# A change to a kernel

A Trainium2 kernel in raw Bass for eight cores. Each change is traced through the code before it is run; then its result is given, and at the end why.

## The inputs

From the reference program:

~~~python
kernel_name = 'mk_seq_postln_d1_jaxref_1024_eec7fc'
def setup_inputs(seed: int = 0):
    np.random.seed(seed)
    _w = jnp.asarray
    def _L0_attn_setup():
        import jax, jax.numpy as jnp
        import numpy as np
        B, T, C = (2, 2048, 1024)
        N_HEAD = 16
        HEAD_DIM = C // N_HEAD
        ATTN_MODE = 'local'
        LOCAL_ATTN_CTX = 256
        def build_mask(n, attn_mode, local_attn_ctx):
            i = jnp.arange(n)[:, None]
            j = jnp.arange(n)[None, :]
            causal = j <= i
            if attn_mode == 'all':
                return causal
            if attn_mode == 'local':
                return causal & (j >= i - local_attn_ctx)
            if attn_mode == 'strided':
                return causal & (j % local_attn_ctx == 0)
            raise ValueError(attn_mode)
        key = jax.random.key(seed)
        k1, k2, k3 = jax.random.split(key, 3)
        s = 0.02
        return {'x': jax.random.normal(k1, (B, T, C), dtype=jnp.float32), 'W_attn': jax.random.normal(k2, (C, 3 * C), dtype=jnp.float32) * s, 'b_attn': jnp.zeros((3 * C,), dtype=jnp.float32), 'W_proj': jax.random.normal(k3, (C, C), dtype=jnp.float32) * s, 'b_proj': jnp.zeros((C,), dtype=jnp.float32)}
    _L0_attn_in = _L0_attn_setup()
    def _L0_ffn_setup():
        import jax, jax.numpy as jnp
        import numpy as np
        LN_EPS = 1e-12
        key = jax.random.key(seed)
        ks = jax.random.split(key, 8)
        B, S, H, I, E = (4, 2048, 1024, 4096, 8)
        sH = 1.0 / np.sqrt(H)
        sI = 1.0 / np.sqrt(I)
        return {'hidden_states': jax.random.normal(ks[0], (B, S, H), dtype=jnp.float32), 'Wr': jax.random.uniform(ks[1], (E, H), jnp.float32, -sH, sH), 'W1': jax.random.uniform(ks[2], (E, H, I), jnp.float32, -sH, sH), 'b1': jax.random.uniform(ks[3], (E, I), jnp.float32, -sH, sH), 'Wo': jax.random.uniform(ks[4], (I, H), jnp.float32, -sI, sI), 'bo': jax.random.uniform(ks[5], (H,), jnp.float32, -sI, sI), 'gamma': jnp.ones((H,), jnp.float32), 'beta': jnp.zeros((H,), jnp.float32)}
    _L0_ffn_in = _L0_ffn_setup()
    _d = {
        "L0_attn_x": _L0_attn_in["x"],
        "L0_attn_W_attn": _L0_attn_in["W_attn"],
        "L0_attn_b_attn": _L0_attn_in["b_attn"],
        "L0_attn_W_proj": _L0_attn_in["W_proj"],
        "L0_attn_b_proj": _L0_attn_in["b_proj"],
        "L0_ffn_Wr": _L0_ffn_in["Wr"],
        "L0_ffn_W1": _L0_ffn_in["W1"],
        "L0_ffn_b1": _L0_ffn_in["b1"],
        "L0_ffn_Wo": _L0_ffn_in["Wo"],
        "L0_ffn_bo": _L0_ffn_in["bo"],
        "L0_ffn_gamma": _L0_ffn_in["gamma"],
        "L0_ffn_beta": _L0_ffn_in["beta"],
    }
    _x0 = _d["L0_attn_x"]
    _d["L0_attn_x"] = jax.random.normal(jax.random.fold_in(jax.random.key(seed), 1), (2, 8192, 1024), dtype=_x0.dtype)
    del _x0
    return _d
~~~

## The kernel

This version passes the check below. Parts that the changes do not touch are left out, as marked.

~~~python
import numpy as np
import ml_dtypes
from contextlib import ExitStack
import concourse.bass as bass
import concourse.mybir as mybir
from concourse.bass import IndirectOffsetOnAxis
from concourse.bass_utils import run_bass_kernel_spmd
F32 = mybir.dt.float32
BF16 = mybir.dt.bfloat16
U32 = mybir.dt.uint32
I32 = mybir.dt.int32
AF = mybir.ActivationFunctionType
ALU = mybir.AluOpType
AX = mybir.AxisListType
NCORES = 8
B, T, C = 2, 8192, 1024
TCORE = 2048
HALO = 256
NTT = 16
NTQ = 18
NH, HD = 16, 64
W3 = 384
FF = 4096
NE = 8
NP = 23
NJ = 24
BANK = 32768
BIG = 65536.0
NKC = 8
NEG = -1.0e30
NSL = 8
EPS1 = 1e-5
EPS2 = 1e-12
CHUNKS = [list(range(4 * c2, min(4 * c2 + 4, NTQ))) for c2 in range(5)]
def qtiles(ch):
    return [2, 3] if ch == 0 else CHUNKS[ch]
def build_program():
    nc = bass.Bass("TRN2", target_bir_lowering=False)
    d_x = nc.dram_tensor("x_ext", [NTQ * 128, C], F32, kind="ExternalInput").ap()
    d_wa = nc.dram_tensor("w_attn", [C, 3 * C], F32, kind="ExternalInput").ap()
    d_ba = nc.dram_tensor("b_attn", [3 * C], F32, kind="ExternalInput").ap()
    d_wp = nc.dram_tensor("w_proj", [C, C], F32, kind="ExternalInput").ap()
    d_bp = nc.dram_tensor("b_proj", [C], F32, kind="ExternalInput").ap()
    d_wrt = nc.dram_tensor("wr_t", [C, NE], F32, kind="ExternalInput").ap()
    d_w = nc.dram_tensor("w_all", [NE + 1, 8, 128, 4096], F32, kind="ExternalInput").ap()
    d_b1 = nc.dram_tensor("b1_rows", [NE, 4, 128, 1024], F32, kind="ExternalInput").ap()
    d_bo = nc.dram_tensor("bo", [C], F32, kind="ExternalInput").ap()
    d_gam = nc.dram_tensor("gamma", [C], F32, kind="ExternalInput").ap()
    d_bet = nc.dram_tensor("beta", [C], F32, kind="ExternalInput").ap()
    d_msk = nc.dram_tensor("masks", [3, 128, W3], F32, kind="ExternalInput").ap()
    d_out = nc.dram_tensor("out", [TCORE, C], F32, kind="ExternalOutput").ap()
    d_x1 = nc.dram_tensor("x1_scratch", [TCORE, C], F32, kind="Internal").ap()
    d_idx = nc.dram_tensor("idx_scratch", [TCORE], F32, kind="Internal").ap()
    d_wb = nc.dram_tensor("w_bf", [NE + 1, 8, 128, 4096], BF16, kind="Internal").ap()
    d_xg = nc.dram_tensor("xg_scratch", [NP * 128, C], BF16, kind="Internal").ap()
    d_h = nc.dram_tensor("h_scratch", [NP * 128, FF], BF16, kind="Internal").ap()
# ... lines 57 to 60 left out
    row_f32 = np.concatenate([
        np.arange(NE), 128 * np.arange(1, 16), np.tril(np.ones((NE, NE))).reshape(-1),
        np.arange(NJ), 128 * np.arange(8)]).astype(np.float32)
    lane_f32 = (np.arange(128) + BIG).astype(np.float32)[:, None]
    cst = nc.inline_tensor(np.concatenate([np.tile(row_f32[None, :], (128, 1)), lane_f32], 1),
                           "cst_f32").ap()
    ident_f32 = nc.inline_tensor(np.eye(128, dtype=np.float32), "ident_f32").ap()
    st = ExitStack()
    sb = lambda name, shape, dt: st.enter_context(nc.sbuf_tensor(name, shape, dt))
    sem = lambda name: st.enter_context(nc.semaphore(name))
# ... lines 71 to 74 left out
    t_wrt = sb("wrt", [128, NKC * NE], F32)
# ... lines 76 to 84 left out
    q_wb = sem("q_wb")
# ... lines 86 to 115 left out
    SETUP = 16 * 11
    GSETUP = 16 * 5
    WSEM = 16 * NKC
    a_st = ExitStack()
    asb = lambda name, shape, dt: a_st.enter_context(nc.sbuf_tensor(name, shape, dt))
# ... lines 121 to 148 left out
    aps = lambda name, shape, dt: a_st.enter_context(nc.psum_tensor(name, shape, dt))
# ... lines 150 to 154 left out
    def row(sl):
        return stream[:, (sl % NSL) * C:(sl % NSL + 1) * C]
    def bcast_src(dap, off, n):
        return bass.AP(dap.tensor, off, [[0, 128], [1, n]])
    def n_x(tq):
        return 16 * (tq // 6 + 1)
    def n_group(tt, g):
        return 4 * tt + g + 1
    def n_head(tt, g, h):
        return 16 * tt + 4 * g + h + 1
    def n_trb(tt, g, sub):
        return 9 * tt + 2 * g + sub + 1
# ... lines 167 to 171 left out
        for kc in range(NKC):
# ... lines 173 to 192 left out
    def attn_gpsimd(e):
# ... lines 194 to 197 left out
        for q_w, off in ((q_wk, C), (q_wv, 2 * C), (q_wq, 0)):
# ... lines 199 to 201 left out
        for kc in range(NKC):
            e.dma_start(t_wpb[:, kc * C:(kc + 1) * C],
                        d_wp[kc * 128:(kc + 1) * 128, :]).then_inc(q_wsetup, 16)
        for x in range(NE + 1):
            for c in range(8):
                e.dma_start(d_wb[x, c].rearrange("p (k i) -> (p k) i", i=2048),
                            d_w[x, c].rearrange("p (k i) -> (p k) i", i=2048)).then_inc(q_wb, 16)
# ... lines 209 to 213 left out
        e.wait_ge(q_wb, 16 * 8 * (NE + 1))
    def attn_scalar(e):
        e.wait_ge(q_setup, SETUP)
        for ch, tiles in enumerate(CHUNKS):
            wc = len(tiles) * 128
            qoff = 256 if ch == 0 else 0
            for tq in tiles:
                e.wait_ge(q_x[tq % 6], n_x(tq))
                if tq >= 2:
                    e.wait_ge(s_trp, tq - 1)
                e.copy(t_xc[:, (tq % 2) * C:(tq % 2 + 1) * C], row(tq)).then_inc(s_cast, 1)
            s0 = tiles[0] % NSL
            for fc in range(NKC):
                if fc % 4 == 0:
                    e.wait_ge(s_kmm, NKC * ch + fc + 4)
                kdst = (t_kring[:].rearrange("p (s c) -> p s c", s=NSL)
                        [:, s0:s0 + len(tiles), fc * 128:(fc + 1) * 128])
                ksrc = p_sc4[fc % 4][:, 0:wc].rearrange("p (t c) -> p t c", c=128)
                e.activation(kdst, ksrc, AF.Identity,
                             bias=t_bqk[:, 8 + fc:9 + fc]).then_inc(s_kev, 1)
            e.wait_ge(s_bqs, 1)
            for fc in range(NKC):
                if fc % 4 == 0:
                    e.wait_ge(s_qmm, NKC * ch + fc + 4)
                e.activation(t_q4[:, fc * 512 + qoff:fc * 512 + wc],
                             p_sc4[fc % 4][:, qoff:wc], AF.Identity, scale=0.125,
                             bias=t_bqs[:, fc:fc + 1]).then_inc(s_qev, 1)
            for tq in qtiles(ch):
                tt = tq - 2
                for g in range(4):
                    e.wait_ge(s_mask, n_head(tt, g, 3))
                    if n_group(tt, g) > 2:
                        e.wait_ge(s_red, n_group(tt, g) - 2)
                        e.wait_ge(s_pt, 2 * (n_group(tt, g) - 2))
                    e.activation(t_prob[:, (g % 2) * 4 * W3:(g % 2 + 1) * 4 * W3],
                                 t_scf[:], AF.Exp).then_inc(s_exp, 1)
                e.wait_ge(s_ln, 8 * tt + 7)
                e.activation(t_stat[:, 4:5], t_stat[:, 3:4], AF.Ln).then_inc(s_rs, 1)
                e.wait_ge(s_rs, 2 * tt + 1)
                e.activation(t_stat[:, 5:6], t_stat[:, 4:5], AF.Exp,
                             scale=-0.5).then_inc(s_rs, 1)
# ... lines 255 to 387 left out
        for kc in range(NKC):
# ... lines 389 to 503 left out
    cursor = [18944]
    def at(name, shape, dt):
        t = nc.alloc_sbuf_tensor_at(name, shape, dt, offset=cursor[0])
        cursor[0] += -(-shape[1] * (2 if dt == BF16 else 4) // 32) * 32
        return t
    t_cst = at("cst", [128, 120], F32)
    t_ustr = at("ustrict", [128, 128], BF16)
    t_ones = at("ones", [128, 128], BF16)
    t_bo = at("bo_bc", [128, C], F32)
    t_gam = at("gam_bc", [128, C], F32)
    t_bet = at("bet_bc", [128, C], F32)
# ... lines 515 to 518 left out
    k_row = t_cst[:, 111:119]
    k_p = t_cst[:, 119:120]
    t_xg = at("xg", [128, 2 * C], BF16)
    t_xgT = at("xgT", [128, 2 * C], BF16)
# ... lines 523 to 535 left out
    t_pr = at("pr", [128, NJ * NE], F32)
    t_ej = at("ej", [128, NJ], F32)
    t_chg = at("chg", [128, NJ], F32)
    t_wr = at("wrow", [128, NJ], F32)
    t_br = at("brow", [128, NJ], F32)
    t_miss = at("miss", [128, NJ], F32)
    t_wi = at("wi", [128, 8 * NP], I32)
    t_bi = at("bi", [128, 4 * NP], I32)
    t_hst = at("hst", [128, 2 * FF], BF16)
    t_stat2 = at("stat2", [128, 2 * 32], F32)
    t_wo = at("wo", [128, BANK], BF16)
    first = cursor[0]
    t_bank = at("bank", [128, BANK], BF16)
    t_b1 = at("b1row", [128, FF], F32)
    cursor[0] = first
    t_hg = at("hg", [128, 2 * FF], BF16)
    t_hT = at("hT", [128, 2 * FF], BF16)
# ... lines 553 to 558 left out
    ps_st = ExitStack()
    p2 = [ps_st.enter_context(nc.psum_tensor(f"p2_{i}", [128, 1024], F32)) for i in range(4)]
    p_h = [p2[i][:] for i in range(3)]
    p_t = p2[3][:, 0:512].bitcast(BF16)
# ... lines 563 to 566 left out
    q_vec = sem("q_vec")
    q_idl = sem("q_idl")
    q_xb = [sem(f"q_xb{i}") for i in range(8)]
    q_sc = [sem(f"q_sc{i}") for i in range(8)]
    q_w = [sem(f"q_w{i}") for i in range(8)]
    q_b = [sem(f"q_b{c}") for c in range(4)]
    q_w0 = [sem(f"q_w0_{i}") for i in range(8)]
    q_b0 = [sem(f"q_b0_{c}") for c in range(4)]
    q_wo = sem("q_wo")
    q_gx = [sem("q_gx0"), sem("q_gx1")]
    q_hs = [sem("q_hs0"), sem("q_hs1")]
# ... lines 578 to 583 left out
    s_tb = sem("s_tb")
    s_xt = sem("s_xt")
    s_xe = sem("s_xe")
    s_hm = sem("s_hm")
    s_bias = sem("s_bias")
    s_gel = sem("s_gel")
# ... lines 590 to 598 left out
    NTAB = 18
    def run(i):
        return t_bank[:, i * 4096:(i + 1) * 4096]
    def b1(c):
        return t_b1[:, c * 1024:(c + 1) * 1024]
    def je(ap):
        return ap.rearrange("p (j e) -> p j e", e=NE)
    def je_row(ap):
        return ap.rearrange("p e -> p () e").broadcast_to([128, NJ, NE])
    def je_col(ap):
        return ap.rearrange("p j -> p j ()").broadcast_to([128, NJ, NE])
    def ffn_sync(e):
        e.dma_start(t_idx[:], bass.AP(d_idx.tensor, 0, [[1, 128], [128, NTT]]),
                    allow_slow_non_contiguous=True).then_inc(q_idl, 16)
        for i in range(8):
            e.dma_start(run(i), d_wb[0, i]).then_inc(q_w0[i], 16)
            if i % 2 == 1:
                e.dma_start(b1(i // 2), d_b1[0, i // 2]).then_inc(q_b0[i // 2], 16)
        for j in range(NP):
            if j >= 2:
                e.wait_ge(s_xt, j - 1)
            else:
                for t in range(8):
                    e.wait_ge(q_sc[t], 32)
            e.dma_start(t_xg[:, (j % 2) * C:(j % 2 + 1) * C],
                        d_xg[j * 128:(j + 1) * 128, :]).then_inc(q_gx[j % 2], 16)
            if j == 4:
                for i in range(8):
                    e.dma_start(t_wo[:, i * 4096:(i + 1) * 4096],
                                d_wb[NE, i]).then_inc(q_wo, 16)
            if j >= 1:
                e.wait_ge(s_gel, 4 * j)
                e.dma_start(d_h[(j - 1) * 128:j * 128, :],
                            t_hst[:, ((j - 1) % 2) * FF:((j - 1) % 2 + 1) * FF]
                            ).then_inc(q_hs[(j - 1) % 2], 16)
        e.wait_ge(s_gel, 4 * NP)
        e.dma_start(d_h[(NP - 1) * 128:NP * 128, :], t_hst[:, 0:FF]).then_inc(q_hs[0], 16)
        e.wait_ge(s_hm, 8 * NP)
        e.wait_ge(s_bias, 4 * NP)
        for tt in range(NTT):
            if tt >= 2:
                e.wait_ge(s_xa, 2 * tt - 2)
            e.dma_start(t_x1[:, (tt % 2) * C:(tt % 2 + 1) * C],
                        d_x1[tt * 128:(tt + 1) * 128, :]).then_inc(q_x1[tt % 2], 16)
            if tt >= 1:
                e.wait_ge(s_of, tt)
                e.dma_start(d_out[(tt - 1) * 128:tt * 128, :],
                            t_o[:, ((tt - 1) % 2) * C:((tt - 1) % 2 + 1) * C]
                            ).then_inc(q_o[(tt - 1) % 2], 16)
        e.wait_ge(s_of, NTT)
        e.dma_start(d_out[(NTT - 1) * 128:NTT * 128, :], t_o[:, C:2 * C]).then_inc(q_o[1], 16)
        e.wait_ge(q_o[0], 16 * 8)
        e.wait_ge(q_o[1], 16 * 8)
    def bound(e, name, top):
        r = e.alloc_register(name)
        e.reg_mov(r, top)
        return e.snap(r)
    def ffn_gpsimd(e):
        h_top = bound(e, "h_top", NP * 128 - 1)
        w_top = bound(e, "w_top", NE * 1024 - 1)
        b_top = bound(e, "b_top", NE * 512 - 1)
        for t in range(8):
            e.dma_start(t_hst[:, t * C:(t + 1) * C],
                        d_x1[t * 128:(t + 1) * 128, :]).then_inc(q_xb[t], 16)
        for t in range(NTT):
            if t == 0:
                e.wait_ge(s_tb, 10)
            e.wait_ge(q_xb[t % 8], 16 * (t // 8 + 1))
            e.indirect_dma_start(
                d_xg, IndirectOffsetOnAxis(ap=t_sloti[:, t:t + 1], axis=0),
                t_hst[:, (t % 8) * C:(t % 8 + 1) * C], None,
                bounds_check=h_top, oob_is_err=False).then_inc(q_sc[t % 8], 16)
            if t < 8:
                e.wait_ge(q_sc[t], 16)
                e.dma_start(t_hst[:, t * C:(t + 1) * C],
                            d_x1[(t + 8) * 128:(t + 9) * 128, :]).then_inc(q_xb[t], 16)
        e.wait_ge(s_tb, NTAB)
        w_rows = d_wb.rearrange("e i p k -> (e i p) k")
        b_rows = d_b1.rearrange("e c p k -> (e c p) k")
        for j in range(NP - 1):
            for i in range(8):
                e.wait_ge(s_hm, 8 * j + i + 1)
                e.indirect_dma_start(
                    run(i), None, w_rows,
                    IndirectOffsetOnAxis(ap=t_wi[:, i * NP + j:i * NP + j + 1], axis=0),
                    bounds_check=w_top, oob_is_err=False).then_inc(q_w[i], 16)
                if i % 2 == 1:
                    c = i // 2
                    e.wait_ge(s_bias, 4 * j + c + 1)
                    e.indirect_dma_start(
                        b1(c), None, b_rows,
                        IndirectOffsetOnAxis(ap=t_bi[:, c * NP + j:c * NP + j + 1], axis=0),
                        bounds_check=b_top, oob_is_err=False).then_inc(q_b[c], 16)
        e.wait_ge(s_hm, 8 * NP)
        e.wait_ge(s_bias, 4 * NP)
        e.wait_ge(q_vec, 16 * 3)
        e.wait_ge(q_hs[0], 16 * 12)
        e.wait_ge(q_hs[1], 16 * 11)
        for tt in range(-1, NTT):
            k = tt + 1
            if k < NTT:
                if k >= 2:
                    e.wait_ge(s_ht, 4 * (k - 1))
                e.indirect_dma_start(
                    t_hg[:, (k % 2) * FF:(k % 2 + 1) * FF], None,
                    d_h, IndirectOffsetOnAxis(ap=t_sloti[:, k:k + 1], axis=0),
                    bounds_check=h_top, oob_is_err=False).then_inc(q_hg[k % 2], 16)
            if tt < 0:
                continue
            x0 = (tt % 2) * C
            e.wait_ge(q_x1[tt % 2], 16 * (tt // 2 + 1))
            if tt >= 2:
                e.wait_ge(s_v, 11 * (tt - 1))
            e.tensor_tensor(t_xbo[:, x0:x0 + C], t_x1[:, x0:x0 + C], t_bo[:],
                            op=ALU.add).then_inc(s_xa, 1)
            e.tensor_tensor(t_xbe[:, x0:x0 + C], t_x1[:, x0:x0 + C], t_bet[:],
                            op=ALU.add).then_inc(s_xa, 1)
    def ffn_tensor(e):
        e.wait_ge(q_cst, 16 * 4)
        e.wait_ge(s_oh, 2)
        e.matmul(p_rank[:, 0:17 * NE], t_ustr[:], t_oh[:], start=True, stop=False)
        for t in range(NTT):
            nb = 16 - t
            mm = e.matmul(p_rank[:, (t + 1) * NE:17 * NE].rearrange("p (b e) -> p b e", e=NE),
                          t_ones[:],
                          t_oh[:, t * NE:(t + 1) * NE].rearrange("p e -> p () e")
                          .broadcast_to([128, nb, NE]),
                          start=False, stop=(t == NTT - 1))
        mm.then_inc(s_rkm, 1)
        e.wait_ge(q_gx[0], 16)
        ffn_transpose(e, 0)
        for j in range(NP):
            e.wait_ge(s_xe, j + 1)
            for c in range(4):
                g = 4 * j + c
                if g >= 3:
                    e.wait_ge(s_gel, g - 2)
                for half in range(2):
                    i = 2 * c + half
                    if j == 0:
                        e.wait_ge(q_w0[i], 16)
                    else:
                        e.wait_ge(q_w[i], 16 * j)
                    for kc in range(NKC):
                        mm = e.matmul(
                            p_h[g % 3][:, half * 512:(half + 1) * 512],
                            t_xgT[:, (j % 2) * C + kc * 128:(j % 2) * C + (kc + 1) * 128],
                            t_bank[:, i * 4096 + kc * 512:i * 4096 + (kc + 1) * 512],
                            start=(kc == 0), stop=(kc == NKC - 1))
                    mm.then_inc(s_hm, 1)
                if c == 1 and j + 1 < NP:
                    e.wait_ge(q_gx[(j + 1) % 2], 16 * ((j + 1) // 2 + 1))
                    ffn_transpose(e, j + 1)
        e.wait_ge(q_wo, 16 * 8)
        e.wait_ge(s_gel, 4 * NP)
        e.wait_ge(s_xe, NP)
        ffn_h_transpose(e, 0)
        for tt in range(NTT):
            if tt + 1 < NTT:
                ffn_h_transpose(e, tt + 1)
            for i in range(4):
                e.wait_ge(s_he[i], tt + 1)
            if tt >= 2:
                e.wait_ge(s_v, 11 * (tt - 2) + 1)
            for half in range(2):
                for ic in range(32):
                    mm = e.matmul(p_y[tt % 2][:, half * 512:(half + 1) * 512],
                                  t_hT[:, (tt % 2) * FF + ic * 128:(tt % 2) * FF + (ic + 1) * 128],
                                  t_wo[:, ic * 1024 + half * 512:ic * 1024 + (half + 1) * 512],
                                  start=(ic == 0), stop=(ic == 31))
            mm.then_inc(s_ym, 1)
    def ffn_transpose(e, j):
        if j >= 1:
            e.wait_ge(s_xe, j)
        for kc in range(NKC):
            mm = e.transpose(p_t[:, kc * 128:(kc + 1) * 128],
                             t_xg[:, (j % 2) * C + kc * 128:(j % 2) * C + (kc + 1) * 128],
                             t_identb[:])
        mm.then_inc(s_xt, 1)
    def ffn_h_transpose(e, tt):
        e.wait_ge(q_hg[tt % 2], 16 * (tt // 2 + 1))
        for i in range(4):
            if tt >= 1:
                e.wait_ge(s_he[i], tt)
            for kc in range(NKC):
                c0 = (tt % 2) * FF + i * 1024 + kc * 128
                mm = e.transpose(p_ht[i][:, kc * 128:(kc + 1) * 128], t_hg[:, c0:c0 + 128],
                                 t_identb[:])
            mm.then_inc(s_ht, 1)
    def ffn_scalar(e):
# ... lines 789 to 792 left out
        e.dma_start(t_bo[:], bcast_src(d_bo, 0, C)).then_inc(q_vec, 16)
        e.dma_start(t_gam[:], bcast_src(d_gam, 0, C)).then_inc(q_vec, 16)
        e.dma_start(t_bet[:], bcast_src(d_bet, 0, C)).then_inc(q_vec, 16)
        e.wait_ge(s_xt, 1)
        e.copy(t_xgT[:, 0:C], p_t).then_inc(s_xe, 1)
        for j in range(NP):
            for c in range(4):
                g = 4 * j + c
                if c == 2 and j + 1 < NP:
                    k = j + 1
                    e.wait_ge(s_xt, k + 1)
                    if k >= 2:
                        e.wait_ge(s_hm, 8 * (k - 1))
                    e.copy(t_xgT[:, (k % 2) * C:(k % 2 + 1) * C], p_t).then_inc(s_xe, 1)
                e.wait_ge(s_bias, g + 1)
                if c == 0 and j >= 2:
                    e.wait_ge(q_hs[j % 2], 16 * (j // 2))
                h0 = (j % 2) * FF + c * 1024
                e.activation(t_hst[:, h0:h0 + 1024], p_h[g % 3], AF.Gelu).then_inc(s_gel, 1)
# ... lines 812 to 841 left out
    def ffn_vector(e):
# ... lines 843 to 857 left out
        for j in range(NP):
            for c in range(4):
                g = 4 * j + c
                if j == 0:
                    e.wait_ge(q_b0[c], 16)
                else:
                    e.wait_ge(q_b[c], 16 * j)
                e.wait_ge(s_hm, 8 * j + 2 * c + 2)
                e.tensor_tensor(p_h[g % 3], p_h[g % 3], b1(c), op=ALU.add).then_inc(s_bias, 1)
        e.wait_ge(q_vec, 16 * 3)
        for i in range(2, 4):
            e.wait_ge(s_ht, i + 1)
# ... lines 870 to 912 left out
    def ffn_tables(e):
# ... lines 914 to 950 left out
        e.tensor_tensor(t_chg[:, 0:NP], t_ej[:, 1:NJ], t_ej[:, 0:NP],
                        op=ALU.subtract).then_inc(s_tb, 1)
        e.wait_ge(s_tb, 13)
        e.tensor_scalar(t_miss[:, 0:NP], t_chg[:, 0:NP], -BIG, k_p, op0=ALU.mult,
                        op1=ALU.add).then_inc(s_tb, 1)
        e.wait_ge(s_tb, 14)
        e.scalar_tensor_tensor(t_wr[:, 0:NP], t_ej[:, 1:NJ], 1024.0, t_miss[:, 0:NP],
                               op0=ALU.mult, op1=ALU.add).then_inc(s_tb, 1)
        e.scalar_tensor_tensor(t_br[:, 0:NP], t_ej[:, 1:NJ], 512.0, t_miss[:, 0:NP],
                               op0=ALU.mult, op1=ALU.add).then_inc(s_tb, 1)
        e.wait_ge(s_tb, 16)
        e.tensor_tensor(t_wi[:].rearrange("p (i j) -> p i j", j=NP),
                        t_wr[:, 0:NP].rearrange("p j -> p () j").broadcast_to([128, 8, NP]),
                        k_row.rearrange("p i -> p i ()").broadcast_to([128, 8, NP]),
                        op=ALU.add).then_inc(s_tb, 1)
        e.tensor_tensor(t_bi[:].rearrange("p (i j) -> p i j", j=NP),
                        t_br[:, 0:NP].rearrange("p j -> p () j").broadcast_to([128, 4, NP]),
                        k_row[:, 0:4].rearrange("p i -> p i ()").broadcast_to([128, 4, NP]),
                        op=ALU.add).then_inc(s_tb, 1)
        e.wait_ge(s_tb, NTAB)
    with nc.Block() as block:
        block.sync(ffn_sync)
# ... lines 973 to 979 left out
_NC_CACHE = {}
def _get_nc():
    if "nc" not in _NC_CACHE:
        _NC_CACHE["nc"] = build_program()
    return _NC_CACHE["nc"]
def _build_masks(seq0):
    p = np.arange(128)[:, None]
    f = np.arange(W3)[None, :]
    out = np.zeros((3, 128, W3), dtype=np.float32)
    for v in range(3):
        tt = v if v < 2 else 2
        allowed = (f >= p) & (f <= p + 256)
        if v < 2:
            kseq = seq0 - 256 + tt * 128 + f
            allowed = allowed & (kseq >= 0)
        out[v] = np.where(allowed, 0.0, NEG)
    return out
def kernel(L0_attn_x, L0_attn_W_attn, L0_attn_b_attn, L0_attn_W_proj, L0_attn_b_proj,
# ... lines 998 to 1004 left out
    wrt = np.ascontiguousarray(np.asarray(L0_ffn_Wr, dtype=np.float32).T)
    w_all = np.empty((NE + 1, 8, 128, 4096), dtype=np.float32)
    w_all[:NE] = (np.asarray(L0_ffn_W1, dtype=np.float32).reshape(NE, 8, 128, 8, 512)
                  .transpose(0, 3, 2, 1, 4).reshape(NE, 8, 128, 4096))
    w_all[NE] = (np.asarray(L0_ffn_Wo, dtype=np.float32).reshape(8, 4, 128, 1024)
                 .transpose(0, 2, 1, 3).reshape(8, 128, 4096))
    b1 = np.repeat(np.asarray(L0_ffn_b1, dtype=np.float32).reshape(NE, 4, 1, 1024), 128, axis=2)
    bo = np.ascontiguousarray(np.asarray(L0_ffn_bo, dtype=np.float32))
    gam = np.ascontiguousarray(np.asarray(L0_ffn_gamma, dtype=np.float32))
    bet = np.ascontiguousarray(np.asarray(L0_ffn_beta, dtype=np.float32))
    in_maps = []
    for c in range(NCORES):
# ... lines 1017 to 1023 left out
        in_maps.append({
            "x_ext": xe, "w_attn": wa, "b_attn": ba, "w_proj": wp, "b_proj": bp,
            "wr_t": wrt, "w_all": w_all, "b1_rows": b1, "bo": bo, "gamma": gam,
# ... lines 1027 to 1033 left out
~~~

## The check

Each version is built for the chip and then run in the instruction-level simulator with its race detector on. The run must end, and the outputs must be finite and agree with the reference within bounds. A version can fail by a data race, a semaphore race, a deadlock, NaN or inf, wrong values, a read of memory that it has not written, or a refusal by the build. The simulator fills memory that was never written with NaN and refuses most reads of bytes that still belong to an earlier tile.

## Change 1, to the kernel above

~~~diff
--- before.py
+++ after.py
@@ -9,6 +9,7 @@
 BF16 = mybir.dt.bfloat16
 U32 = mybir.dt.uint32
 I32 = mybir.dt.int32
+U8 = mybir.dt.uint8
 AF = mybir.ActivationFunctionType
 ALU = mybir.AluOpType
 AX = mybir.AxisListType
@@ -25,7 +26,12 @@
 NP = 23
 NJ = 24
 BANK = 32768
-BIG = 65536.0
+RING = 98304
+REGION = 8192
+NREG = 12
+NTAB = 14
+NHS = 4
+NXG = 3
 NKC = 8
 NEG = -1.0e30
 NSL = 8
@@ -43,7 +49,7 @@
     d_bp = nc.dram_tensor("b_proj", [C], F32, kind="ExternalInput").ap()
     d_wrt = nc.dram_tensor("wr_t", [C, NE], F32, kind="ExternalInput").ap()
     d_w = nc.dram_tensor("w_all", [NE + 1, 8, 128, 4096], F32, kind="ExternalInput").ap()
-    d_b1 = nc.dram_tensor("b1_rows", [NE, 4, 128, 1024], F32, kind="ExternalInput").ap()
+    d_b1 = nc.dram_tensor("b1", [NE, FF], F32, kind="ExternalInput").ap()
     d_bo = nc.dram_tensor("bo", [C], F32, kind="ExternalInput").ap()
     d_gam = nc.dram_tensor("gamma", [C], F32, kind="ExternalInput").ap()
     d_bet = nc.dram_tensor("beta", [C], F32, kind="ExternalInput").ap()
@@ -51,7 +57,6 @@
     d_out = nc.dram_tensor("out", [TCORE, C], F32, kind="ExternalOutput").ap()
     d_x1 = nc.dram_tensor("x1_scratch", [TCORE, C], F32, kind="Internal").ap()
     d_idx = nc.dram_tensor("idx_scratch", [TCORE], F32, kind="Internal").ap()
-    d_wb = nc.dram_tensor("w_bf", [NE + 1, 8, 128, 4096], BF16, kind="Internal").ap()
     d_xg = nc.dram_tensor("xg_scratch", [NP * 128, C], BF16, kind="Internal").ap()
     d_h = nc.dram_tensor("h_scratch", [NP * 128, FF], BF16, kind="Internal").ap()
     ident_bf = nc.inline_tensor(np.eye(128, dtype=ml_dtypes.bfloat16), "ident_bf").ap()
@@ -60,10 +65,8 @@
     ones_bf = nc.inline_tensor(np.ones((128, 128), dtype=ml_dtypes.bfloat16), "ones_bf").ap()
     row_f32 = np.concatenate([
         np.arange(NE), 128 * np.arange(1, 16), np.tril(np.ones((NE, NE))).reshape(-1),
-        np.arange(NJ), 128 * np.arange(8)]).astype(np.float32)
-    lane_f32 = (np.arange(128) + BIG).astype(np.float32)[:, None]
-    cst = nc.inline_tensor(np.concatenate([np.tile(row_f32[None, :], (128, 1)), lane_f32], 1),
-                           "cst_f32").ap()
+        np.arange(NJ)]).astype(np.float32)
+    cst = nc.inline_tensor(np.tile(row_f32[None, :], (128, 1)), "cst_f32").ap()
     ident_f32 = nc.inline_tensor(np.eye(128, dtype=np.float32), "ident_f32").ap()
     st = ExitStack()
     sb = lambda name, shape, dt: st.enter_context(nc.sbuf_tensor(name, shape, dt))
@@ -82,7 +85,6 @@
     q_x = [sem(f"q_x{i}") for i in range(6)]
     q_spill = sem("q_spill")
     q_idx = sem("q_idx")
-    q_wb = sem("q_wb")
     s_bqs = sem("s_bqs")
     s_cast = sem("s_cast")
     s_trp = sem("s_trp")
@@ -202,16 +204,11 @@
         for kc in range(NKC):
             e.dma_start(t_wpb[:, kc * C:(kc + 1) * C],
                         d_wp[kc * 128:(kc + 1) * 128, :]).then_inc(q_wsetup, 16)
-        for x in range(NE + 1):
-            for c in range(8):
-                e.dma_start(d_wb[x, c].rearrange("p (k i) -> (p k) i", i=2048),
-                            d_w[x, c].rearrange("p (k i) -> (p k) i", i=2048)).then_inc(q_wb, 16)
         e.memset(t_zero[:], 0.0).then_inc(s_zero, 1)
         e.wait_ge(s_zero, 1)
         for j in range(NP):
             e.dma_start(d_xg[j * 128:(j + 1) * 128, :], t_zero[:]).then_inc(q_zero, 16)
         e.wait_ge(q_zero, 16 * NP)
-        e.wait_ge(q_wb, 16 * 8 * (NE + 1))
     def attn_scalar(e):
         e.wait_ge(q_setup, SETUP)
         for ch, tiles in enumerate(CHUNKS):
@@ -506,20 +503,13 @@
         t = nc.alloc_sbuf_tensor_at(name, shape, dt, offset=cursor[0])
         cursor[0] += -(-shape[1] * (2 if dt == BF16 else 4) // 32) * 32
         return t
-    t_cst = at("cst", [128, 120], F32)
+    t_cst = at("cst", [128, 111], F32)
     t_ustr = at("ustrict", [128, 128], BF16)
     t_ones = at("ones", [128, 128], BF16)
-    t_bo = at("bo_bc", [128, C], F32)
-    t_gam = at("gam_bc", [128, C], F32)
-    t_bet = at("bet_bc", [128, C], F32)
     k_iota = t_cst[:, 0:8]
     k_128 = t_cst[:, 8:23]
     k_tri = t_cst[:, 23:87]
     k_j = t_cst[:, 87:111]
-    k_row = t_cst[:, 111:119]
-    k_p = t_cst[:, 119:120]
-    t_xg = at("xg", [128, 2 * C], BF16)
-    t_xgT = at("xgT", [128, 2 * C], BF16)
     t_idx = at("idx", [128, NTT], F32)
     t_oh = at("oh", [128, 17 * NE], BF16)
     t_ohr = at("ohr", [128, NTT * NE], F32)
@@ -533,48 +523,52 @@
     t_slotf = at("slotf", [128, NTT], F32)
     t_sloti = at("sloti", [128, NTT], I32)
     t_cmp = at("cmp", [128, NJ * NE], F32)
-    t_pr = at("pr", [128, NJ * NE], F32)
     t_ej = at("ej", [128, NJ], F32)
-    t_chg = at("chg", [128, NJ], F32)
-    t_wr = at("wrow", [128, NJ], F32)
-    t_br = at("brow", [128, NJ], F32)
-    t_miss = at("miss", [128, NJ], F32)
-    t_wi = at("wi", [128, 8 * NP], I32)
-    t_bi = at("bi", [128, 4 * NP], I32)
-    t_hst = at("hst", [128, 2 * FF], BF16)
+    t_wofs = at("wofs", [128, NJ], I32)
+    t_bofs = at("bofs", [128, NJ], I32)
     t_stat2 = at("stat2", [128, 2 * 32], F32)
-    t_wo = at("wo", [128, BANK], BF16)
-    first = cursor[0]
-    t_bank = at("bank", [128, BANK], BF16)
-    t_b1 = at("b1row", [128, FF], F32)
-    cursor[0] = first
-    t_hg = at("hg", [128, 2 * FF], BF16)
-    t_hT = at("hT", [128, 2 * FF], BF16)
+    t_hst = at("hst", [128, NHS * 512], BF16)
+    t_xg = at("xg", [128, NXG * C], BF16)
+    p2_first = cursor[0]
+    t_xgT = at("xgT", [128, NP * C], BF16)
+    b1_at = cursor[0]
+    assert b1_at + NE * 2048 <= RING
+    cursor[0] = p2_first
+    t_bo = at("bo_bc", [128, C], F32)
+    t_gam = at("gam_bc", [128, C], F32)
+    t_bet = at("bet_bc", [128, C], F32)
     t_x1 = at("x1", [128, 2 * C], F32)
     t_xbo = at("xbo", [128, 2 * C], F32)
     t_xbe = at("xbe", [128, 2 * C], F32)
     t_z = at("z", [128, 2 * C], F32)
     t_u = at("u", [128, 2 * C], F32)
     t_o = at("o", [128, 2 * C], F32)
+    assert cursor[0] <= RING
+    cursor[0] = RING
+    t_hg = at("hg", [128, 2 * FF], BF16)
+    t_hT = at("hT", [128, 2 * FF], BF16)
+    t_wo = at("wo", [128, BANK], BF16)
+    cursor[0] = RING + 8 * REGION
+    t_x1b = at("x1b", [128, NTT * C], BF16)
+    ring = nc.alloc_sbuf_tensor_at("ring", [128, NREG * REGION], U8, offset=RING)
+    t_b1 = nc.alloc_sbuf_tensor_at("b1_all", [128, NE * 2048], U8, offset=b1_at)
     ps_st = ExitStack()
     p2 = [ps_st.enter_context(nc.psum_tensor(f"p2_{i}", [128, 1024], F32)) for i in range(4)]
-    p_h = [p2[i][:] for i in range(3)]
-    p_t = p2[3][:, 0:512].bitcast(BF16)
+    p_h = [p2[i // 2][:, (i % 2) * 512:(i % 2 + 1) * 512] for i in range(6)]
+    p_t = [p2[3][:, i * 512:(i + 1) * 512].bitcast(BF16) for i in range(2)]
     p_rank = p2[3][:, 512:1024]
     p_y = [p2[i][:] for i in range(2)]
     p_ht = [p2[2 + i // 2][:, (i % 2) * 512:(i % 2 + 1) * 512].bitcast(BF16) for i in range(4)]
     q_cst = sem("q_cst")
     q_vec = sem("q_vec")
     q_idl = sem("q_idl")
-    q_xb = [sem(f"q_xb{i}") for i in range(8)]
-    q_sc = [sem(f"q_sc{i}") for i in range(8)]
-    q_w = [sem(f"q_w{i}") for i in range(8)]
-    q_b = [sem(f"q_b{c}") for c in range(4)]
-    q_w0 = [sem(f"q_w0_{i}") for i in range(8)]
-    q_b0 = [sem(f"q_b0_{c}") for c in range(4)]
+    q_xb = sem("q_xb")
+    q_sc = sem("q_sc")
+    q_w = [sem(f"q_w{i}") for i in range(NE)]
+    q_b = [sem(f"q_b{i}") for i in range(NE)]
     q_wo = sem("q_wo")
-    q_gx = [sem("q_gx0"), sem("q_gx1")]
-    q_hs = [sem("q_hs0"), sem("q_hs1")]
+    q_gx = [sem(f"q_gx{i}") for i in range(NXG)]
+    q_hs = [sem(f"q_hs{i}") for i in range(NHS)]
     q_hg = [sem("q_hg0"), sem("q_hg1")]
     q_x1 = [sem("q_x1_0"), sem("q_x1_1")]
     q_o = [sem("q_o0"), sem("q_o1")]
@@ -596,45 +590,44 @@
     s_u2 = sem("s_u2")
     s_of = sem("s_of")
     s_rstd = sem("s_rstd")
-    NTAB = 18
-    def run(i):
-        return t_bank[:, i * 4096:(i + 1) * 4096]
-    def b1(c):
-        return t_b1[:, c * 1024:(c + 1) * 1024]
+    NG = 8 * NP
+    def region(n):
+        r0 = (n % NREG) * REGION
+        return ring[:, r0:r0 + REGION].bitcast(BF16)
+    def b1(x):
+        return t_b1[:, x * 2048:(x + 1) * 2048].bitcast(F32)
     def je(ap):
         return ap.rearrange("p (j e) -> p j e", e=NE)
     def je_row(ap):
         return ap.rearrange("p e -> p () e").broadcast_to([128, NJ, NE])
     def je_col(ap):
         return ap.rearrange("p j -> p j ()").broadcast_to([128, NJ, NE])
+    def n_hs(g):
+        return 16 * (g // NHS + 1)
     def ffn_sync(e):
         e.dma_start(t_idx[:], bass.AP(d_idx.tensor, 0, [[1, 128], [128, NTT]]),
                     allow_slow_non_contiguous=True).then_inc(q_idl, 16)
-        for i in range(8):
-            e.dma_start(run(i), d_wb[0, i]).then_inc(q_w0[i], 16)
-            if i % 2 == 1:
-                e.dma_start(b1(i // 2), d_b1[0, i // 2]).then_inc(q_b0[i // 2], 16)
+        for x in range(NE):
+            e.dma_start(b1(x), bcast_src(d_b1, x * FF, 512)).then_inc(q_b[x], 16)
         for j in range(NP):
-            if j >= 2:
-                e.wait_ge(s_xt, j - 1)
-            else:
-                for t in range(8):
-                    e.wait_ge(q_sc[t], 32)
-            e.dma_start(t_xg[:, (j % 2) * C:(j % 2 + 1) * C],
-                        d_xg[j * 128:(j + 1) * 128, :]).then_inc(q_gx[j % 2], 16)
-            if j == 4:
-                for i in range(8):
-                    e.dma_start(t_wo[:, i * 4096:(i + 1) * 4096],
-                                d_wb[NE, i]).then_inc(q_wo, 16)
-            if j >= 1:
-                e.wait_ge(s_gel, 4 * j)
-                e.dma_start(d_h[(j - 1) * 128:j * 128, :],
-                            t_hst[:, ((j - 1) % 2) * FF:((j - 1) % 2 + 1) * FF]
-                            ).then_inc(q_hs[(j - 1) % 2], 16)
-        e.wait_ge(s_gel, 4 * NP)
-        e.dma_start(d_h[(NP - 1) * 128:NP * 128, :], t_hst[:, 0:FF]).then_inc(q_hs[0], 16)
-        e.wait_ge(s_hm, 8 * NP)
-        e.wait_ge(s_bias, 4 * NP)
+            if j == 0:
+                e.wait_ge(q_sc, 16 * NTT)
+            if j >= NXG:
+                e.wait_ge(s_xt, j - NXG + 1)
+            e.dma_start(t_xg[:, (j % NXG) * C:(j % NXG + 1) * C],
+                        d_xg[j * 128:(j + 1) * 128, :]).then_inc(q_gx[j % NXG], 16)
+        for c in range(8):
+            for j in range(15, NP):
+                if c < 7:
+                    x = j - 15
+                    e.wait_ge(s_bias, NP * c + j + 1)
+                    e.dma_start(b1(x), bcast_src(d_b1, x * FF + (c + 1) * 512, 512)
+                                ).then_inc(q_b[x], 16)
+        e.wait_ge(s_hm, NG)
+        e.dma_start(t_bo[:], bcast_src(d_bo, 0, C)).then_inc(q_vec, 16)
+        e.dma_start(t_gam[:], bcast_src(d_gam, 0, C)).then_inc(q_vec, 16)
+        e.dma_start(t_bet[:], bcast_src(d_bet, 0, C)).then_inc(q_vec, 16)
+        e.wait_ge(s_bias, NG)
         for tt in range(NTT):
             if tt >= 2:
                 e.wait_ge(s_xa, 2 * tt - 2)
@@ -655,45 +648,31 @@
         return e.snap(r)
     def ffn_gpsimd(e):
         h_top = bound(e, "h_top", NP * 128 - 1)
-        w_top = bound(e, "w_top", NE * 1024 - 1)
-        b_top = bound(e, "b_top", NE * 512 - 1)
-        for t in range(8):
-            e.dma_start(t_hst[:, t * C:(t + 1) * C],
-                        d_x1[t * 128:(t + 1) * 128, :]).then_inc(q_xb[t], 16)
         for t in range(NTT):
-            if t == 0:
-                e.wait_ge(s_tb, 10)
-            e.wait_ge(q_xb[t % 8], 16 * (t // 8 + 1))
+            e.dma_start(t_x1b[:, t * C:(t + 1) * C],
+                        d_x1[t * 128:(t + 1) * 128, :]).then_inc(q_xb, 16)
+        for x in range(NE):
+            ffn_load(e, 0, x)
+        e.wait_ge(s_tb, 10)
+        e.wait_ge(q_xb, 16 * NTT)
+        for t in range(NTT):
             e.indirect_dma_start(
                 d_xg, IndirectOffsetOnAxis(ap=t_sloti[:, t:t + 1], axis=0),
-                t_hst[:, (t % 8) * C:(t % 8 + 1) * C], None,
-                bounds_check=h_top, oob_is_err=False).then_inc(q_sc[t % 8], 16)
-            if t < 8:
-                e.wait_ge(q_sc[t], 16)
-                e.dma_start(t_hst[:, t * C:(t + 1) * C],
-                            d_x1[(t + 8) * 128:(t + 9) * 128, :]).then_inc(q_xb[t], 16)
-        e.wait_ge(s_tb, NTAB)
-        w_rows = d_wb.rearrange("e i p k -> (e i p) k")
-        b_rows = d_b1.rearrange("e c p k -> (e c p) k")
-        for j in range(NP - 1):
-            for i in range(8):
-                e.wait_ge(s_hm, 8 * j + i + 1)
-                e.indirect_dma_start(
-                    run(i), None, w_rows,
-                    IndirectOffsetOnAxis(ap=t_wi[:, i * NP + j:i * NP + j + 1], axis=0),
-                    bounds_check=w_top, oob_is_err=False).then_inc(q_w[i], 16)
-                if i % 2 == 1:
-                    c = i // 2
-                    e.wait_ge(s_bias, 4 * j + c + 1)
-                    e.indirect_dma_start(
-                        b1(c), None, b_rows,
-                        IndirectOffsetOnAxis(ap=t_bi[:, c * NP + j:c * NP + j + 1], axis=0),
-                        bounds_check=b_top, oob_is_err=False).then_inc(q_b[c], 16)
-        e.wait_ge(s_hm, 8 * NP)
-        e.wait_ge(s_bias, 4 * NP)
-        e.wait_ge(q_vec, 16 * 3)
-        e.wait_ge(q_hs[0], 16 * 12)
-        e.wait_ge(q_hs[1], 16 * 11)
+                t_x1b[:, t * C:(t + 1) * C], None,
+                bounds_check=h_top, oob_is_err=False).then_inc(q_sc, 16)
+        e.wait_ge(q_sc, 16 * NTT)
+        for n in range(NE, 8 * NE):
+            if n >= NREG:
+                e.wait_ge(s_hm, NP * ((n - NREG) // NE) + 16 + (n - NREG) % NE)
+            ffn_load(e, n // NE, n % NE)
+        for i in range(8):
+            n = 8 * NE + i
+            e.wait_ge(s_hm, NP * ((n - NREG) // NE) + 16 + (n - NREG) % NE)
+            e.dma_start(t_wo[:, i * 4096:(i + 1) * 4096].rearrange("p (k i) -> p k i", i=2048),
+                        d_w[NE, i].rearrange("p (k i) -> p k i", i=2048)).then_inc(q_wo, 16)
+        e.wait_ge(s_hm, NG)
+        for i in range(NHS):
+            e.wait_ge(q_hs[i], n_hs(NG - NHS + i))
         for tt in range(-1, NTT):
             k = tt + 1
             if k < NTT:
@@ -704,6 +683,7 @@
                     d_h, IndirectOffsetOnAxis(ap=t_sloti[:, k:k + 1], axis=0),
                     bounds_check=h_top, oob_is_err=False).then_inc(q_hg[k % 2], 16)
             if tt < 0:
+                e.wait_ge(q_vec, 16 * 3)
                 continue
             x0 = (tt % 2) * C
             e.wait_ge(q_x1[tt % 2], 16 * (tt // 2 + 1))
@@ -713,6 +693,9 @@
                             op=ALU.add).then_inc(s_xa, 1)
             e.tensor_tensor(t_xbe[:, x0:x0 + C], t_x1[:, x0:x0 + C], t_bet[:],
                             op=ALU.add).then_inc(s_xa, 1)
+    def ffn_load(e, c, x):
+        e.dma_start(region(NE * c + x).rearrange("p (k i) -> p k i", i=2048),
+                    d_w[x, c].rearrange("p (k i) -> p k i", i=2048)).then_inc(q_w[x], 16)
     def ffn_tensor(e):
         e.wait_ge(q_cst, 16 * 4)
         e.wait_ge(s_oh, 2)
@@ -725,33 +708,43 @@
                           .broadcast_to([128, nb, NE]),
                           start=False, stop=(t == NTT - 1))
         mm.then_inc(s_rkm, 1)
-        e.wait_ge(q_gx[0], 16)
-        ffn_transpose(e, 0)
-        for j in range(NP):
-            e.wait_ge(s_xe, j + 1)
-            for c in range(4):
-                g = 4 * j + c
-                if g >= 3:
-                    e.wait_ge(s_gel, g - 2)
-                for half in range(2):
-                    i = 2 * c + half
+        slot_ofs = [e.alloc_register(f"w_slot{j}") for j in range(NP)]
+        addr = e.alloc_register("w_addr")
+        back = e.alloc_register("w_wrap")
+        at_addr = bass.RuntimeValue.of_register_unchecked(
+            addr, min_val=RING, max_val=RING + NREG * REGION - 1024, out_of_modulus=1024)
+        e.wait_ge(s_tb, NTAB)
+        for c in range(8):
+            first = (NE * c) % NREG
+            for j in range(NP):
+                g = NP * c + j
+                if c == 0:
                     if j == 0:
-                        e.wait_ge(q_w0[i], 16)
-                    else:
-                        e.wait_ge(q_w[i], 16 * j)
-                    for kc in range(NKC):
-                        mm = e.matmul(
-                            p_h[g % 3][:, half * 512:(half + 1) * 512],
-                            t_xgT[:, (j % 2) * C + kc * 128:(j % 2) * C + (kc + 1) * 128],
-                            t_bank[:, i * 4096 + kc * 512:i * 4096 + (kc + 1) * 512],
-                            start=(kc == 0), stop=(kc == NKC - 1))
-                    mm.then_inc(s_hm, 1)
-                if c == 1 and j + 1 < NP:
-                    e.wait_ge(q_gx[(j + 1) % 2], 16 * ((j + 1) // 2 + 1))
-                    ffn_transpose(e, j + 1)
+                        ffn_transpose(e, 0)
+                    if j + 1 < NP:
+                        ffn_transpose(e, j + 1)
+                    e.reg_load(slot_ofs[j], t_wofs[0:1, j:j + 1])
+                    e.wait_ge(s_xe, j + 1)
+                if j < NE:
+                    e.wait_ge(q_w[j], 16 * (c + 1))
+                if g >= 6:
+                    e.wait_ge(s_gel, g - 5)
+                if first + NE <= NREG:
+                    e.reg_add(addr, slot_ofs[j], RING + first * REGION)
+                else:
+                    e.reg_alu(back, slot_ofs[j], (NREG - first) * REGION, ALU.is_ge)
+                    e.reg_alu(back, back, -NREG * REGION, ALU.mult)
+                    e.reg_add(addr, slot_ofs[j], RING + first * REGION)
+                    e.reg_add(addr, addr, back)
+                for kc in range(NKC):
+                    if kc > 0:
+                        e.reg_add(addr, addr, 1024)
+                    mm = e.matmul(p_h[g % 6], t_xgT[:, j * C + kc * 128:j * C + (kc + 1) * 128],
+                                  ring[:, bass.ds(at_addr - RING, 1024)].bitcast(BF16),
+                                  start=(kc == 0), stop=(kc == NKC - 1))
+                mm.then_inc(s_hm, 1)
         e.wait_ge(q_wo, 16 * 8)
-        e.wait_ge(s_gel, 4 * NP)
-        e.wait_ge(s_xe, NP)
+        e.wait_ge(s_gel, NG)
         ffn_h_transpose(e, 0)
         for tt in range(NTT):
             if tt + 1 < NTT:
@@ -768,11 +761,12 @@
                                   start=(ic == 0), stop=(ic == 31))
             mm.then_inc(s_ym, 1)
     def ffn_transpose(e, j):
-        if j >= 1:
-            e.wait_ge(s_xe, j)
+        e.wait_ge(q_gx[j % NXG], 16 * (j // NXG + 1))
+        if j >= 2:
+            e.wait_ge(s_xe, j - 1)
         for kc in range(NKC):
-            mm = e.transpose(p_t[:, kc * 128:(kc + 1) * 128],
-                             t_xg[:, (j % 2) * C + kc * 128:(j % 2) * C + (kc + 1) * 128],
+            mm = e.transpose(p_t[j % 2][:, kc * 128:(kc + 1) * 128],
+                             t_xg[:, (j % NXG) * C + kc * 128:(j % NXG) * C + (kc + 1) * 128],
                              t_identb[:])
         mm.then_inc(s_xt, 1)
     def ffn_h_transpose(e, tt):
@@ -790,25 +784,20 @@
         e.dma_start(t_identb[:], ident_bf).then_inc(q_cst, 16)
         e.dma_start(t_ustr[:], ustrict_bf).then_inc(q_cst, 16)
         e.dma_start(t_ones[:], ones_bf).then_inc(q_cst, 16)
-        e.dma_start(t_bo[:], bcast_src(d_bo, 0, C)).then_inc(q_vec, 16)
-        e.dma_start(t_gam[:], bcast_src(d_gam, 0, C)).then_inc(q_vec, 16)
-        e.dma_start(t_bet[:], bcast_src(d_bet, 0, C)).then_inc(q_vec, 16)
-        e.wait_ge(s_xt, 1)
-        e.copy(t_xgT[:, 0:C], p_t).then_inc(s_xe, 1)
-        for j in range(NP):
-            for c in range(4):
-                g = 4 * j + c
-                if c == 2 and j + 1 < NP:
-                    k = j + 1
-                    e.wait_ge(s_xt, k + 1)
-                    if k >= 2:
-                        e.wait_ge(s_hm, 8 * (k - 1))
-                    e.copy(t_xgT[:, (k % 2) * C:(k % 2 + 1) * C], p_t).then_inc(s_xe, 1)
+        ffn_evict(e, 0)
+        for c in range(8):
+            for j in range(NP):
+                g = NP * c + j
+                if c == 0 and j + 1 < NP:
+                    ffn_evict(e, j + 1)
                 e.wait_ge(s_bias, g + 1)
-                if c == 0 and j >= 2:
-                    e.wait_ge(q_hs[j % 2], 16 * (j // 2))
-                h0 = (j % 2) * FF + c * 1024
-                e.activation(t_hst[:, h0:h0 + 1024], p_h[g % 3], AF.Gelu).then_inc(s_gel, 1)
+                if g >= NHS:
+                    e.wait_ge(q_hs[g % NHS], n_hs(g - NHS))
+                h0 = (g % NHS) * 512
+                e.activation(t_hst[:, h0:h0 + 512], p_h[g % 6], AF.Gelu).then_inc(s_gel, 1)
+                e.wait_ge(s_gel, g + 1)
+                e.dma_start(d_h[j * 128:(j + 1) * 128, c * 512:(c + 1) * 512],
+                            t_hst[:, h0:h0 + 512]).then_inc(q_hs[g % NHS], 16)
         for i in range(2):
             e.wait_ge(s_ht, i + 1)
             e.copy(t_hT[:, i * 1024:(i + 1) * 1024], p_ht[i]).then_inc(s_he[i], 1)
@@ -839,6 +828,9 @@
                 e.wait_ge(q_o[tt % 2], 16 * (tt // 2))
             e.activation(t_o[:, x0:x0 + C], t_z[:, x0:x0 + C], AF.Identity,
                          bias=sc[:, 31:32], scale=sc[:, 30:31]).then_inc(s_of, 1)
+    def ffn_evict(e, j):
+        e.wait_ge(s_xt, j + 1)
+        e.copy(t_xgT[:, j * C:(j + 1) * C], p_t[j % 2]).then_inc(s_xe, 1)
     def ffn_vector(e):
         e.memset(t_oh[:, 16 * NE:17 * NE], 0.0).then_inc(s_oh, 1)
         e.wait_ge(q_cst, 16 * 4)
@@ -855,15 +847,22 @@
         e.reduce_sum(t_rank[:].rearrange("p t -> p t ()"),
                      t_ohr[:].rearrange("p (t e) -> p t e", e=NE), axis=AX.X).then_inc(s_rk, 1)
         ffn_tables(e)
-        for j in range(NP):
-            for c in range(4):
-                g = 4 * j + c
-                if j == 0:
-                    e.wait_ge(q_b0[c], 16)
-                else:
-                    e.wait_ge(q_b[c], 16 * j)
-                e.wait_ge(s_hm, 8 * j + 2 * c + 2)
-                e.tensor_tensor(p_h[g % 3], p_h[g % 3], b1(c), op=ALU.add).then_inc(s_bias, 1)
+        slot_ofs = [e.alloc_register(f"b_slot{j}") for j in range(NP)]
+        addr = e.alloc_register("b_addr")
+        at_addr = bass.RuntimeValue.of_register_unchecked(
+            addr, min_val=b1_at, max_val=b1_at + 7 * 2048, out_of_modulus=64)
+        for c in range(8):
+            for j in range(NP):
+                g = NP * c + j
+                if c == 0:
+                    e.reg_load(slot_ofs[j], t_bofs[0:1, j:j + 1])
+                if j < NE:
+                    e.wait_ge(q_b[j], 16 * (c + 1))
+                e.wait_ge(s_hm, g + 1)
+                e.reg_add(addr, slot_ofs[j], b1_at)
+                e.tensor_tensor(p_h[g % 6], p_h[g % 6],
+                                t_b1[:, bass.ds(at_addr - b1_at, 2048)].bitcast(F32),
+                                op=ALU.add).then_inc(s_bias, 1)
         e.wait_ge(q_vec, 16 * 3)
         for i in range(2, 4):
             e.wait_ge(s_ht, i + 1)
@@ -948,25 +947,10 @@
         e.wait_ge(s_tb, 11)
         e.reduce_sum(t_ej[:].rearrange("p j -> p j ()"), je(t_cmp[:]), axis=AX.X).then_inc(s_tb, 1)
         e.wait_ge(s_tb, 12)
-        e.tensor_tensor(t_chg[:, 0:NP], t_ej[:, 1:NJ], t_ej[:, 0:NP],
-                        op=ALU.subtract).then_inc(s_tb, 1)
-        e.wait_ge(s_tb, 13)
-        e.tensor_scalar(t_miss[:, 0:NP], t_chg[:, 0:NP], -BIG, k_p, op0=ALU.mult,
-                        op1=ALU.add).then_inc(s_tb, 1)
-        e.wait_ge(s_tb, 14)
-        e.scalar_tensor_tensor(t_wr[:, 0:NP], t_ej[:, 1:NJ], 1024.0, t_miss[:, 0:NP],
-                               op0=ALU.mult, op1=ALU.add).then_inc(s_tb, 1)
-        e.scalar_tensor_tensor(t_br[:, 0:NP], t_ej[:, 1:NJ], 512.0, t_miss[:, 0:NP],
-                               op0=ALU.mult, op1=ALU.add).then_inc(s_tb, 1)
-        e.wait_ge(s_tb, 16)
-        e.tensor_tensor(t_wi[:].rearrange("p (i j) -> p i j", j=NP),
-                        t_wr[:, 0:NP].rearrange("p j -> p () j").broadcast_to([128, 8, NP]),
-                        k_row.rearrange("p i -> p i ()").broadcast_to([128, 8, NP]),
-                        op=ALU.add).then_inc(s_tb, 1)
-        e.tensor_tensor(t_bi[:].rearrange("p (i j) -> p i j", j=NP),
-                        t_br[:, 0:NP].rearrange("p j -> p () j").broadcast_to([128, 4, NP]),
-                        k_row[:, 0:4].rearrange("p i -> p i ()").broadcast_to([128, 4, NP]),
-                        op=ALU.add).then_inc(s_tb, 1)
+        e.tensor_scalar(t_wofs[:], t_ej[:], 7.0, REGION, op0=ALU.min,
+                        op1=ALU.mult).then_inc(s_tb, 1)
+        e.tensor_scalar(t_bofs[:], t_ej[:], 7.0, 2048.0, op0=ALU.min,
+                        op1=ALU.mult).then_inc(s_tb, 1)
         e.wait_ge(s_tb, NTAB)
     with nc.Block() as block:
         block.sync(ffn_sync)
@@ -1008,7 +992,7 @@
                   .transpose(0, 3, 2, 1, 4).reshape(NE, 8, 128, 4096))
     w_all[NE] = (np.asarray(L0_ffn_Wo, dtype=np.float32).reshape(8, 4, 128, 1024)
                  .transpose(0, 2, 1, 3).reshape(8, 128, 4096))
-    b1 = np.repeat(np.asarray(L0_ffn_b1, dtype=np.float32).reshape(NE, 4, 1, 1024), 128, axis=2)
+    b1 = np.ascontiguousarray(np.asarray(L0_ffn_b1, dtype=np.float32))
     bo = np.ascontiguousarray(np.asarray(L0_ffn_bo, dtype=np.float32))
     gam = np.ascontiguousarray(np.asarray(L0_ffn_gamma, dtype=np.float32))
     bet = np.ascontiguousarray(np.asarray(L0_ffn_beta, dtype=np.float32))
@@ -1023,7 +1007,7 @@
             xe[:] = x[base - HALO:base + TCORE]
         in_maps.append({
             "x_ext": xe, "w_attn": wa, "b_attn": ba, "w_proj": wp, "b_proj": bp,
-            "wr_t": wrt, "w_all": w_all, "b1_rows": b1, "bo": bo, "gamma": gam,
+            "wr_t": wrt, "w_all": w_all, "b1": b1, "bo": bo, "gamma": gam,
             "beta": bet, "masks": _build_masks(seq0),
         })
     nc = _get_nc()
~~~

### Trace

1. The diff, in order.
- Constants: adds U8, RING=98304, REGION=8192, NREG=12, NTAB=14, NHS=4, NXG=3. Drops BIG.
- DRAM: `b1` becomes [NE, FF]. `d_wb`, its cast copies and `q_wb` go.
- SBUF: `t_xgT` holds 23 tiles, `t_xg` 3, `t_hst` 4 of 512. `ring` and `t_b1` are byte tensors, with `t_wo`, `t_hg`, `t_hT`, `t_x1b` laid over the ring.
- PSUM: `p_h` is six single banks and `p_t` two.
- Semaphores: `q_xb` and `q_sc` become single, `q_w` and `q_b` are per expert, `q_gx` ×3, `q_hs` ×4.
- Engines: chunk-outer loops. TensorE and VectorE use register addresses. Scalar stores to `d_h`. Sync refills biases. GpSimd casts weights from `d_w` straight into the ring.
- Tables: ends with `t_wofs` and `t_bofs`. Host: `b1` is not repeated.

2. Space. Ring end is 98304 + 12·8192 = 196608 bytes, inside about 208 KiB. `t_hg` 16384 + `t_hT` 16384 + `t_wo` 65536 = 98304, exactly 12 regions, so `t_wo` slice i is region 4+i. `t_x1b` is 32768 bytes, regions 8 to 11. Lower half: 18944, visible small tables about 3.2 KB, `t_hst` 4096, `t_xg` 6144, `t_xgT` 47104, biases 16384: about 95.8 KB plus the unprinted tables of lines 526 to 532. The total against RING cannot be formed; `assert b1_at + NE * 2048 <= RING` guards it.

3. Tables. `s_tb` reaches 12 at the `t_ej` reduction, then two increments make 14 = NTAB. Both register-loading engines pass 14 first: TensorE by `e.wait_ge(s_tb, NTAB)`, VectorE at the end of `ffn_tables`. The offsets are min(e,7)·8192 and min(e,7)·2048, both within int32 and exact.

4. Does a tile's expert exceed the expert waited for? Tile j < 8 waits `q_w[j]`. `k_128` and NP = 16+7 suggest that each expert owns at least one tile, giving e_j ≤ j; the deciding table lines are left out. The old kernel also preloaded expert 0 for tile 0. On that reading, expert x's last tile is at most 15+x, which is the release count `16 + (n - NREG) % NE`.

5. Ring addresses. `first` cycles 0, 8, 4. With 0 and 4 the eight experts fit. With 8, offsets at or above 4·8192 subtract 98304: expert 4 gives (8+4−12) = region 0, matching n=12, 12%12=0. Eight `reg_add` steps of 1024 walk 8192 bytes. The step of 512 bf16 is one bank of fp32 output. Could `at_addr` go stale after `reg_add`? It is built by `of_register_unchecked`, and the operand offset RING + (addr − RING) comes back to the register; whether an expression is cached is builder behaviour not printed, so nothing rests on it.

6. PSUM. Group g writes bank g%6 after `s_gel` ≥ g−5, so group 6 waits for gelu 0. VectorE adds after `s_hm` ≥ g+1, ScalarE reads after `s_bias` ≥ g+1. `p_t[1]` covers `p_rank`'s bank, but transposes follow the NTAB wait, which follows the rank use. Transpose j waits `s_xe` ≥ j−1, releasing the bank of j−2. The final `p_ht` and `p_y` follow `s_gel` ≥ 184. Clean.

7. `t_xg`: load 3 waits `s_xt` ≥ 1, so slot 0 has been read; the transpose had waited `q_gx[0]` ≥ 16, so its semaphore has one load outstanding. `t_hst`: gelu 4 waits `q_hs[0]` ≥ 16; the final count is 46·16 = 736 = `n_hs(180)`. Both close.

8. Biases: refill of expert x for chunk c+1 waits `s_bias` ≥ 23c+16+x. VectorE had passed `q_b[x]` ≥ 16(c+1) at tile x of that chunk, so the earlier bias load has fully landed. One load outstanding on each `q_b`.

9. `q_xb` and `q_sc` each collect 16 DMAs and are waited only at the total 256. No partial value is used. The old multi-buffer waits are removed along with the buffer sharing. Ring loads 8 to 11 overwrite `t_x1b` after `q_sc` ≥ 256, so the bytes are safe.

10. `q_w[x]`: does the same one-outstanding property hold? GpSimd issues loads 0 to 7 with `ffn_load(e, 0, x)`, incrementing `q_w[0..7]`. After the scatter it runs `for n in range(NE, 8 * NE)` with `if n >= NREG`. Thus n=8, which is chunk 1 of expert 0, is issued on `q_w[0]` with no wait on `s_hm` and none on `q_w[0]`. The waits between are `s_tb` 10, `q_xb` and `q_sc`; none is incremented by load 0. TensorE's `e.wait_ge(q_w[0], 16)` is the only reader and is on another engine.

11. Can load 8's increments meet that wait? The Trainium skill's DMA page says a DMA's 16 is made of +1 from engines that finish independently, and that two DMAs in flight sharing one semaphore let the later one's early completions fill the count. Being on one GpSimd queue alone does not order the two loads' increments across the 16 engines. Load 0 could have landed while the scatter ran, yet no wait on `q_w[0]` itself states it.

12. Middle trip, to see whether this is only a start-up case. n=16 (chunk 2, expert 0) waits for the user of n=4: `s_hm` ≥ 0+16+4 = 20. Load 8 must be known landed before `q_w[0]` may take a third load, but TensorE waits `q_w[0]` ≥ 32 only in chunk 1 tile 0, after `s_hm` has reached 23. So 20 does not imply it, and loads 8 and 16 may both be open while TensorE waits for 32. n=17 to 19 repeat it with 21 to 23; even `s_hm` = 23 precedes the wait of expert 3 in chunk 1. By contrast n=20 waits 39, after all chunk-1 waits, and closes. n=24 waits 23+20 = 43, before chunk 2's `q_w[0]` wait for 48, while load 16 may still be open. The pattern recurs for experts 0 to 3, because the ring is 12 deep and the semaphores repeat every 8 loads.

13. Region reuse itself: n=16 lands in region 4, last used by n=4, released at 20 by expert 4's bound. The bytes are ordered on the release side; what fails is the meaning of the fill count.

14. Tail. `t_wo` slice i waits for n=52+i: 23·5+16+4 = 135 for i=0, region 4. `t_hg` waits `s_hm` ≥ 184, and `d_h` reads follow all `q_hs`. `t_bo`, over `t_xgT`, follows `s_hm` at 184; `t_x1` and later buffers over `t_xgT` and biases follow `s_hm` and `s_bias` at 184. `q_wo` is waited at its total. No cycle of waits appears: sync issues all `t_xg` loads before bias refills, and VectorE needs refills only from chunk 1.

15. Weighing. The builder questions (registers, the space assert) have no printed failure. The certain structural fault is in steps 10 to 12: waits on `q_w[0..3]` that two unordered loads can meet, with, likely, the first pair at loads 0 and 8. The consequence for bytes, a read of a half-landed region, would follow from it; the detector should name the semaphore first. The forecast is a semaphore race.

Verdict before the run: it fails with a semaphore race (chance of passing: 17 in 100).

### Result

The version failed with a semaphore race.

~~~text
SemaphoreRace: PE (I-11383) waits for semaphore $149 q_w0 >= 32, which can be met by Pool (I-8050) (incremented it to 32) and also by Pool (I-8063) (incremented it to 48): on hardware the wait may pass after either.
~~~

## Trying a fix

Step 12 found this fault: PE's wait `q_w0 >= 32` counts load 8 (I-8050, to 32) but is also met by load 16 (I-8063, to 48), each from Pool. One semaphore per ring region closes this and step 10's pair; the `s_hm` release already orders each region's refill.

~~~diff
--- before.py
+++ after.py
@@ -565,5 +565,5 @@
     q_xb = sem("q_xb")
     q_sc = sem("q_sc")
-    q_w = [sem(f"q_w{i}") for i in range(NE)]
+    q_w = [sem(f"q_w{i}") for i in range(NREG)]
     q_b = [sem(f"q_b{i}") for i in range(NE)]
     q_wo = sem("q_wo")
@@ -696,5 +696,6 @@
     def ffn_load(e, c, x):
         e.dma_start(region(NE * c + x).rearrange("p (k i) -> p k i", i=2048),
-                    d_w[x, c].rearrange("p (k i) -> p k i", i=2048)).then_inc(q_w[x], 16)
+                    d_w[x, c].rearrange("p (k i) -> p k i", i=2048)
+                    ).then_inc(q_w[(NE * c + x) % NREG], 16)
     def ffn_tensor(e):
         e.wait_ge(q_cst, 16 * 4)
@@ -727,5 +728,6 @@
                     e.wait_ge(s_xe, j + 1)
                 if j < NE:
-                    e.wait_ge(q_w[j], 16 * (c + 1))
+                    n = NE * c + j
+                    e.wait_ge(q_w[n % NREG], 16 * (n // NREG + 1))
                 if g >= 6:
                     e.wait_ge(s_gel, g - 5)
~~~

Load n shares its semaphore only with load n-12, and its `s_hm` wait names a matmul that follows TensorE's wait for n-12. Loads 0 to 11 use twelve different semaphores, and the wait counts follow n // 12. Four semaphores are added, fewer than the change removed. The remaining risk is a hidden fault, chiefly a stale value behind the register addresses or a wrong expert offset from the left-out table lines. Chance of passing: 80 in 100.

The patched version passed the check.

The pass confirms that the race on `q_w` is gone, though the patched version was not run on a chip. The patch cures the fault: each region has its own semaphore, and no wait or overlap is given up. No other place to mend shows. The forecast's "shares its semaphore only with load n-12" is false: all loads with equal n % 12 share one, and n-12 is merely the latest before n.

## Why change 1 failed

The deciding rule is that a later load's increment must be ordered after the consumer's wait for the earlier load, or after the increments which that wait counts; it races when it is ordered after neither. Load 16 was released at `s_hm` 20, which orders it after neither PE's wait for 32 nor the landing of load 8. The Trainium skill's DMA page gives the reason: two DMAs in flight on one semaphore can fill the count early. That page reports stale reads on trn2, so a chip can be harmed (not run). Before the change, slot and semaphore matched: `run(i)` refilled on `q_w[i]` only after `s_hm` had counted the matmuls behind PE's wait for it.

The trace in hindsight. The forecast of a semaphore race was right, and step 12 decided it.

Step 14 has a false sum: "`t_wo` slice i waits for n=52+i: 23·5+16+4 = 135". In the code slice i is n=64+i, which does wait for the user of load 52+i, but (64−12)//8 is 6, so for i=0 the count is 158.

Step 5 is false: "Eight `reg_add` steps of 1024"; `if kc > 0` gives seven.

Step 10 says `e.wait_ge(q_w[0], 16)` "is the only reader"; later chunks wait on `q_w[0]` too, from the same engine.

Step 15 puts "the first pair at loads 0 and 8"; the message names 8 and 16, and why the earlier pair was not reported is not settled. The patched version separates both pairs.

Step 4 rests on left-out table lines for the tiles that each expert owns. The patched version's wait counts and `s_hm` releases rest on the same reading.

To carry over. When loads into a ring share semaphores, check that the wait releasing each load implies either that the consumer has passed its wait for the previous load on that same semaphore or that the previous load has fully landed, not only that the slot is free.
